# A change to a kernel

A Trainium2 kernel in raw Bass. Each change is traced through the code before it is run; then its result is given, and at the end why.

## The inputs

From the reference program:

~~~python
kernel_name = 'mk_gnn_resnorm_d4_gnn_r16_31a1ea'
~~~

The reference program's inputs, by name, type and shape:

~~~text
x: float32 [3125, 64]
src: int32 [103125]
dst: int32 [103125]
edge_attr_16: float32 [103125, 16]
edge_type_16: int32 [103125]
edge_type_4: int32 [103125]
edge_weight1: float32 [103125, 1]
L0_gnn_We: float32 [16, 64]
L0_gnn_be: float32 [64]
L0_gnn_W1: float32 [64, 64]
L0_gnn_b1: float32 [64]
L0_gnn_W2: float32 [64, 64]
L0_gnn_b2: float32 [64]
L1_gnn_We1: float32 [64, 128]
L1_gnn_as_e1: float32 [8, 16]
L1_gnn_ad_e1: float32 [8, 16]
L1_gnn_b_e1: float32 [128]
L1_gnn_bn1_g: float32 [128]
L1_gnn_bn1_b: float32 [128]
L1_gnn_We2: float32 [128, 256]
L1_gnn_as_e2: float32 [8, 32]
L1_gnn_ad_e2: float32 [8, 32]
L1_gnn_b_e2: float32 [32]
L1_gnn_Wd1: float32 [32, 128]
L1_gnn_as_d1: float32 [8, 16]
L1_gnn_ad_d1: float32 [8, 16]
L1_gnn_b_d1: float32 [128]
L1_gnn_bn2_g: float32 [128]
L1_gnn_bn2_b: float32 [128]
L1_gnn_Wd2: float32 [128, 512]
L1_gnn_as_d2: float32 [8, 64]
L1_gnn_ad_d2: float32 [8, 64]
L1_gnn_b_d2: float32 [64]
L2_gnn_W: float32 [4, 64, 64]
L2_gnn_b: float32 [4, 64]
L2_gnn_w_ih: float32 [192, 64]
L2_gnn_w_hh: float32 [192, 64]
L2_gnn_b_ih: float32 [192]
L2_gnn_b_hh: float32 [192]
L3_gnn_weight: float32 [16, 64, 64]
~~~

## The kernel

This version passes the check below. Parts that the changes do not touch are left out, as marked.

~~~python
from contextlib import ExitStack
import concourse.bass as bass
from concourse import mybir
ALU = mybir.AluOpType
ACT = mybir.ActivationFunctionType
# ... lines 6 to 15 stand in the diff
K = 13
NG = NT // K
R = 8 * K
BIG = 1.0e30
CHP = [(c, min(512, NP - c)) for c in range(0, NP, 512)]
CHUNKS = [(0, 4), (4, 4), (8, 4), (12, 1)]
NC_ = len(CHUNKS)
class Sig:
    def __init__(self, sem, step=1):
        self.sem, self.step, self.sent, self.taken = sem, step, 0, 0
    def one(self):
        self.sent += self.step
        return self.sem, self.step
    def now(self):
        return self.sem, self.sent
    def next(self):
        self.taken += self.step
        return self.sem, self.taken
def build(nc, I, out):
    with ExitStack() as ctx:
        ctx.enter_context(nc.allow_non_contiguous_dma(reason="bias columns"))
        v, a, t, g, s = nc.vector, nc.scalar, nc.tensor, nc.gpsimd, nc.sync
        def sb(name, shape, dt=F32):
            return ctx.enter_context(nc.sbuf_tensor(name, shape, dt))
        def sig(name):
            return Sig(ctx.enter_context(nc.semaphore(name)))
        def dsig(name):
            return Sig(ctx.enter_context(nc.semaphore(name)), 16)
        def dram(name, shape, dt=F32):
            return nc.dram_tensor(name, shape, dt).ap()
        ps = [ctx.enter_context(nc.psum_tensor(f"ps{i}", [128, 512], F32)) for i in range(8)]
        V, A, T = sig("dve_done"), sig("act_done"), sig("pe_done")
        t2v, t2a, a2v = sig("pe_for_dve"), sig("pe_for_act"), sig("act_for_dve")
        const = sig("pool_consts")
        ident = sb("ident", [128, 128])
        iota = sb("iota", [128, 128])
        ones = sb("ones", [1, 128])
        srcT = sb("srcT_s", [128, NT], I32)
        dstT = sb("dstT_s", [128, NT], I32)
        rel = sb("rel", [128, NT])
        ns = sb("ns", [SP, SL])
        ne = sb("ne", [SP, SL])
        first = sb("first", [SP, 1], I32)
        start = sb("start", [128, NB], I32)
        xn = sb("xn", [128, NB, D])
        pool = sb("pool", [128, NP + 1600 + 17150])
        xT = pool[:, 0:NP]
        wl = pool[:, NP:NP + 1600]
        arena = pool[:, NP + 1600:NP + 18750]
# ... lines 65 to 77 stand in the diff
        hmT = cst[0:8, 32:32 + R]
        hx = {16: cst[0:8, 160:288], 32: cst[0:8, 288:544], 64: cst[0:8, 544:1056]}
        sel = {32: cst[:, 1056:1088], 64: cst[:, 1088:1152]}
        small = sb("small", [128, 256])
        nsx = sb("nsx", [R, 2, 129])
        pnx = sb("pnx", [R, 2, 128])
        eqf = sb("eqf", [R, 2, 128])
        dr = sb("dr", [R, 2, 130], I32)
# ... lines 86 to 88 left out
        lm = sb("lm", [R, 16])
        cf = sb("cf", [8, 2, K + 1])
        rrow = sb("rrow", [8, K])
        gxs = sb("gxs", [8, 2, K])
        gex = sb("gex", [128, 2, 4, K])
        junk = sb("junk", [R, K])
        cfc = sb("cfc", [R, 1])
# ... lines 96 to 101 stand in the diff
        cb = arena[0:SP, 3000:3016]
        ws = arena[0:SP, 8000:8000 + SL]
        sf, sa_, sb_ = (arena[0:SP, 5000 + SL * j:5000 + SL * (j + 1)] for j in range(3))
        wv = wsT[:, :].rearrange("p (q c) -> p c q", c=7)
# ... lines 106 to 111 stand in the diff
        def barrier():
            for e in (v, a, t, g, s):
                for x in (V, A, T):
                    if x.sent:
                        e.wait_ge(*x.now())
                for x in (t2v, t2a, a2v):
                    if x.sent:
                        e.wait_ge(*x.now())
# ... lines 120 to 122 left out
        def vector_scan(dst, src, back, init):
            v.wait_ge(*V.now())
            if back:
                v.tensor_tensor_scan(out=rv(dst), data0=rv(ne[:, :]), data1=rv(src), initial=init,
                                     op0=ALU.mult, op1=ALU.add).then_inc(*V.one())
            else:
                v.tensor_tensor_scan(out=dst, data0=ns[:, :], data1=src, initial=init,
                                     op0=ALU.mult, op1=ALU.add).then_inc(*V.one())
        def vector_carry(ends, back):
# ... lines 132 to 140 left out
            if back:
                v.tensor_tensor_scan(out=rv(cr[:, 0:SP - 1]), data0=rv(frow[0:1, 1, 1:SP]), data1=rv(er[:, 1:SP]),
                                     initial=0.0, op0=ALU.mult, op1=ALU.add).then_inc(*V.one())
            else:
                v.tensor_tensor_scan(out=cr[:, 1:SP], data0=frow[0:1, 0, 0:SP - 1], data1=er[:, 0:SP - 1],
                                     initial=0.0, op0=ALU.mult, op1=ALU.add).then_inc(*V.one())
# ... lines 147 to 150 left out
        def vector_prep():
# ... lines 152 to 190 left out
            v.tensor_tensor(out=ws, in0=sb_, in1=sf, op=ALU.mult).then_inc(*V.one())
# ... lines 192 to 194 left out
            for c0, m in ((0, 4), (4, 3)):
                v.wait_ge(*t2v.next())
                v.tensor_copy(wv[:, c0:c0 + m, :],
                              ps[c0 // 4][:, 0:SP * m].rearrange("p (c q) -> p c q", q=SP)).then_inc(*V.one())
            v.wait_ge(trow_in.sem, 16)
            v.tensor_tensor(out=whole, in0=ti[:, 0, :], in1=ti[:, 1, :], op=ALU.is_equal).then_inc(*V.one())
            v.wait_ge(*V.now())
            v.tensor_tensor(out=cont, in0=ti[:, 0, :], in1=ti[:, 2, :], op=ALU.is_equal).then_inc(*V.one())
            for o in (cont, whole):
                v.wait_ge(*V.now())
# ... lines 205 to 210 stand in the diff
            for i, (lo, hi) in enumerate(HALVES):
                mm = t.matmul(ps[i][:, 0:hi - lo], ones[0:1, 0:128], brow[:, lo:hi], start=True, stop=True)
            mm.then_inc(*t2v.one())
            t.wait_ge(*mark["cb"])
            for k in range(2):
                mm = t.transpose(ps[2][0:8, SP * k:SP * (k + 1)], cb[:, 8 * k:8 * k + 8], ident[0:SP, 0:SP])
            mm.then_inc(*t2v.one())
            cmp_, cr = small[0:SP, 248:249], small[0:1, SP:2 * SP]
            for back in (False, True):
                t.wait_ge(*mark["ends", back])
                t.transpose(ps[5][0:1, 0:SP], cmp_, ident[0:SP, 0:SP]).then_inc(*t2v.one())
                t.wait_ge(*mark["carried", back])
                t.transpose(ps[6][0:SP, 0:1], cr, ident[0:1, 0:1]).then_inc(*t2v.one())
            t.wait_ge(*mark["ws"])
            for c0, m in ((0, 4), (4, 3)):
                for c in range(c0, c0 + m):
                    mm = t.transpose(ps[c0 // 4][:, SP * (c - c0):SP * (c - c0) + SP],
                                     ws[:, 128 * c:128 * c + 128], ident[0:SP, 0:SP])
                mm.then_inc(*t2v.one())
        def gpsimd_prep():
            g.memset(ident[:, :], 0.0).then_inc(*const.one())
            g.iota(iota[:, :], [[1, 128]], base=0, channel_multiplier=0,
                   allow_small_or_imprecise_dtypes=True).then_inc(*const.one())
# ... lines 234 to 239 stand in the diff
            s.dma_start(cst[:, :], I["cst"][:, :]).then_inc(*lists.one())
            s.dma_start(dstS, I["dstS"][:, :]).then_inc(*lists.one())
            s.dma_start(xn[:, :, :], I["x"].rearrange("(b p) f -> p b f", p=128)).then_inc(*lists.one())
            s.dma_start(xT[0:D, :], I["xT"][:, :]).then_inc(*lists.one())
            s.dma_start(srcS, I["srcS"][:, :]).then_inc(*srcs_in.one())
            s.dma_start(ti.rearrange("h a t -> h (a t)"),
                        I["trow"].rearrange("a t -> (a t)").partition_broadcast(8)).then_inc(*trow_in.one())
            s.wait_ge(*mark["zeros"])
            s.dma_start(edge_d.rearrange("(p j) h -> p (j h)", p=128),
# ... lines 249 to 256 stand in the diff
            _, vals = nc.values_load_multi_w_load_instructions(
                dstT[0:1, s0:s0 + n], engines=[mybir.EngineType.DVE], min_val=0, max_val=N,
                skip_runtime_bounds_check_because="dstT is clamped to 0..N when it is loaded")
            return vals[gi * K - s0:gi * K - s0 + K]
        def vector_add_windows(gi, FA, o, added):
            regs = vector_windows(gi)
            for c, (k0, m) in enumerate(CHUNKS):
                bk = (NC_ * gi + c) % 6
                v.wait_ge(o["mm"].sem, NC_ * gi + c + 1)
                for i in range(m):
# ... lines 267 to 270 left out
                    add = v.tensor_tensor(out=win, in0=win, in1=ps[bk][0:FA, 128 * i:128 * i + 128], op=ALU.add)
                    add.then_inc(*(added.one() if i == m - 1 else V.one()))
        def gpsimd_gather(table, idx, gb, arrived, o):
            for gi in range(NG):
                b = gi % 2
                if gi >= 2:
                    g.wait_ge(o["mm"].sem, NC_ * (gi - 1))
                for k in range(K):
                    c = gi * K + k
                    g.indirect_dma_start(
                        out=gb[b][:, k, :], out_offset=None, in_=table,
                        in_offset=bass.IndirectOffsetOnAxis(ap=idx[:, c:c + 1], axis=0)).then_inc(*arrived[b].one())
# ... lines 283 to 285 left out
                v.wait_ge(o["mm"].sem, NC_ * (gi - 1))
# ... lines 287 to 289 left out
        def tensor_products(gi, msg, oh, FA, o, added):
            b = gi % 2
            for c, (k0, m) in enumerate(CHUNKS):
# ... lines 293 to 295 left out
                for i in range(m):
                    mm = t.matmul(ps[u % 6][0:FA, 128 * i:128 * i + 128], msg[:, k0 + i, :], oh[b][:, k0 + i, :],
# ... lines 298 to 340 left out
        def tensor_to_T():
            t.wait_ge(*mark["normed"])
            for j, b0 in enumerate(range(0, NB, 4)):
# ... lines 344 to 346 left out
                for b in range(b0, b0 + nb):
                    mm = t.transpose(ps[j % 4][0:D, 128 * (b - b0):128 * (b - b0) + 128], xn[:, b, :], ident[:, :])
# ... lines 349 to 356 left out
        def tensor_add_transposed(src):
            for j, b0 in enumerate(range(0, NB, 8)):
                nb = min(8, NB - b0)
                for b in range(b0, b0 + nb):
                    mm = t.transpose(ps[j % 4][:, D * (b - b0):D * (b - b0) + D], src[0:D, 128 * b:128 * b + 128],
                                     ident[0:D, 0:D])
                mm.then_inc(*t2v.one())
# ... lines 364 to 373 left out
        eam = sig("l0_edge_mm")
        o_m = 2 * K * 64 + 2 * K * 128
        mb = [arena[:, o_m + j * K * 65:o_m + (j + 1) * K * 65].rearrange("p (k f) -> p k f", f=65) for j in range(2)]
        o_e = o_m + 2 * K * 65
        ea = [arena[0:17, o_e + j * K * 128:o_e + (j + 1) * K * 128] for j in range(2)]
        deg, cum, onz = acc[64:65, 0:NP], xT[64:65, :], arena[64:65, 0:NP]
        gb0, oh0 = pass_buffers(64)
# ... lines 381 to 386 stand in the diff
            for gi in range(NG):
                b = gi % 2
                vector_onehot(gi, oh0, o_l0)
# ... lines 390 to 393 left out
                v.tensor_tensor(out=gb0[b][:, 0:8, :], in0=gb0[b][:, 0:8, :],
                                in1=ps[6][:, :].rearrange("p (k f) -> p k f", f=64), op=ALU.add).then_inc(*V.one())
                v.tensor_tensor(out=gb0[b][:, 8:K, :], in0=gb0[b][:, 8:K, :],
# ... lines 397 to 402 stand in the diff
        def scalar_l0():
            a.wait_ge(*mark["l0_ready"])
            for gi in range(NG):
                b = gi % 2
                if gi >= 2:
                    a.wait_ge(o_l0["mm"].sem, NC_ * (gi - 1))
                a.wait_ge(*mark["l0_pre", gi])
                a.activation(mb[b][:, :, 0:64], gb0[b], ACT.Relu).then_inc(*o_l0["msg"].one())
        def tensor_l0():
            t.wait_ge(*w0.now())
            for gi in range(NG):
# ... lines 414 to 417 left out
                for k in range(K):
                    mm = t.matmul(ps[6 + k // 8][:, 64 * (k % 8):64 * (k % 8) + 64], ea[b][:, 128 * k:128 * k + 128],
                                  We, start=True, stop=True)
                mm.then_inc(*eam.one())
# ... lines 422 to 424 left out
        def sync_l0():
            s.dma_start(We[0:16, :], I["L0_gnn_We"][:, :]).then_inc(*w0.one())
            s.dma_start(We[16:17, :], I["L0_gnn_be"].unsqueeze(0)).then_inc(*w0.one())
            s.dma_start(W1, I["L0_gnn_W1"][:, :]).then_inc(*w0.one())
            s.dma_start(W2, I["L0_gnn_W2"][:, :]).then_inc(*w0.one())
            s.dma_start(b1, I["L0_gnn_b1"].unsqueeze(1)).then_inc(*w0.one())
            s.dma_start(b2, I["L0_gnn_b2"].unsqueeze(0)).then_inc(*w0.one())
            s.wait_ge(*mark["l0_ready"])
            s.wait_ge(*zeroed.now())
            for gi in range(NG):
                b = gi % 2
# ... lines 436 to 441 stand in the diff
            gpsimd_gather(I["x"], srcT, gb0, arrived_l0, o_l0)
        vector_l0()
        scalar_l0()
# ... lines 445 to 447 left out
        def vector_l0_end():
# ... lines 449 to 451 left out
            v.tensor_tensor_scan(out=cum, data0=onz, data1=deg, initial=0.0, op0=ALU.mult,
                                 op1=ALU.add).then_inc(*V.one())
            v.wait_ge(*V.now())
            v.tensor_tensor(out=cum, in0=cum, in1=deg, op=ALU.subtract).then_inc(*V.one())
            mark["cum"] = V.now()
# ... lines 457 to 462 stand in the diff
                v.tensor_tensor(out=xn[:, b0:b0 + nb, :], in0=xn[:, b0:b0 + nb, :],
                                in1=ps[2 + j % 2][:, 0:D * nb].rearrange("p (b f) -> p b f", f=D),
                                op=ALU.add).then_inc(*V.one())
                mark["mlp", j] = V.now()
        def scalar_l0_end():
            for i, (c, w) in enumerate(CHP):
                a.wait_ge(*t2a.next())
                a.activation(xT[0:D, c:c + w], ps[i % 2][0:D, 0:w], ACT.Gelu, bias=b1).then_inc(*A.one())
                mark["gelu", i] = A.now()
        def tensor_l0_end():
            t.wait_ge(*mark["cum"])
            for b in range(NB):
                mm = t.matmul(ps[7][:, b:b + 1], cum[:, 128 * b:128 * b + 128], onz[:, 0:1], start=True, stop=True)
            mm.then_inc(*t2v.one())
            t.wait_ge(*mark["start"])
            for i, (c, w) in enumerate(CHP):
                if i >= 2:
                    t.wait_ge(*mark["gelu", i - 2])
                t.matmul(ps[i % 2][0:D, 0:w], W1, acc[0:D, c:c + w], start=True, stop=True).then_inc(*t2a.one())
            t.wait_ge(*mark["gelu", len(CHP) - 1])
            for j, b0 in enumerate(range(0, NB, 8)):
# ... lines 484 to 486 left out
                for b in range(b0, b0 + nb):
                    o = ps[2 + j % 2][:, D * (b - b0):D * (b - b0) + D]
                    t.matmul(o, xT[0:D, 128 * b:128 * b + 128], W2, start=True, stop=False)
                    mm = t.matmul(o, ones[0:1, 0:128], b2, start=False, stop=True)
# ... lines 491 to 506 left out
        def gat(name, kin, C, W_in, as_in, ad_in, dst):
# ... lines 508 to 608 left out
            def tensor_table():
                t.wait_ge(gat_w.sem, w0_ + 48)
                t.wait_ge(*mark["wa"])
                for b in range(NB):
                    mm = t.matmul(ps[4][:, 16 * b:16 * b + 16], xT[0:kin, 128 * b:128 * b + 128], wa,
# ... lines 614 to 623 left out
                for n in range(16):
# ... lines 625 to 627 left out
                    for c in range(c0, c0 + m):
                        mm = t.transpose(ps[n % 4][:, SP * (c - c0):SP * (c - c0) + SP],
                                         ed[:, 128 * c:128 * c + 128, h], ident[0:SP, 0:SP])
                    mm.then_inc(*(t2a if n % 2 else t2v).one())
                for n in range(12, 16):
                    t.wait_ge(*mark["sd", n])
            def gpsimd_table():
# ... lines 635 to 638 left out
                for b in range(NB):
                    rows = min(128, N - 128 * b)
                    g.indirect_dma_start(
                        out=edge_d, out_offset=bass.IndirectOffsetOnAxis(ap=start[0:rows, b:b + 1], axis=0),
                        in_=sdn[0:rows, b, :], in_offset=None).then_inc(*gat_sc.one())
# ... lines 644 to 649 stand in the diff
            scalar_table()
            tensor_table()
            sync_table()
            gpsimd_table()
# ... lines 654 to 662 left out
            def vector_flags(gi):
# ... lines 664 to 666 left out
                v.tensor_tensor(out=nsx[:, b, 0:128], in0=dr[:, b, 1:129], in1=dr[:, b, 0:128],
                                op=ALU.is_equal).then_inc(*V.one())
# ... lines 669 to 673 left out
            def vector_chain(gi):
# ... lines 675 to 680 left out
                r0 = rrow[:, :]
# ... lines 682 to 714 left out
                v.tensor_tensor_scan(out=c0[:, 1:K + 1], data0=whole[:, gi * K:gi * K + K], data1=ps[7][0:8, 0:K],
                                     initial=c1[:, K:K + 1], op0=ALU.add, op1=ALU.max).then_inc(*V.one())
# ... lines 717 to 801 left out
            def tensor_chain(gi):
                b = gi % 2
                r0 = rrow[:, :]
# ... lines 805 to 814 left out
                for j in range(2):
                    mm = t.matmul(ps[7][0:8, 16 * j:16 * j + K], lm[:, 8 * j:8 * j + 8], kmask, start=True, stop=True)
# ... lines 817 to 823 left out
                for i in range(na):
                    mm = t.matmul(ps[7][:, 128 + 16 * i:128 + 16 * i + K], hx[C][:, 128 * i:128 * i + 128],
# ... lines 826 to 830 left out
            def tensor_tile(gi, k):
                tile, b3 = gi * K + k, gi % 3
                fb, db, do = banks(tile)
                if k == 0:
                    t.wait_ge(*wready.next())
                ring = 6 if na < 4 else 2
                if tile >= ring:
                    t.wait_ge(tile_add.sem, ta0 + tile - ring + 1)
# ... lines 839 to 844 left out
            def tensor_pass():
                for gi in range(NG + 1):
                    chain = tensor_chain(gi) if gi < NG else iter(())
                    for k in range(K):
                        next(chain, 0)
                        if gi:
                            tensor_tile(gi - 1, k)
            def gpsimd_pass():
# ... lines 853 to 858 stand in the diff
                        g.wait_ge(tile_mm.sem, tm0 + K * (gi - 2))
                    for k in range(K):
                        c = gi * K + k
# ... lines 862 to 867 stand in the diff
                for gi in range(NG):
                    b = gi % 2
                    if gi >= 2:
                        s.wait_ge(sd_used.sem, su0 + gi - 1)
                        s.wait_ge(*mark["flags", gi - 2])
                    s.dma_start(dr[:, b, :], I["dstR"][gi, :, :]).then_inc(*lists_g[b].one())
                    s.dma_start(sdl[:, b, :], sdt_d[:, R * gi:R * gi + R]).then_inc(*lists_g[b].one())
            for gi in range(NG):
                mark["logit", gi] = (logit.sem, logit.sent + gi + 1)
                mark["flags", gi] = (leaky.sem, leaky.sent + gi + 1)
# ... lines 878 to 883 left out
            def vector_divide():
                v.wait_ge(*tile_add.now())
                v.tensor_scalar(accD[:, 0:NP], accD[:, 0:NP], 1e-16, None, ALU.add).then_inc(*V.one())
# ... lines 887 to 905 left out
            def tensor_divide():
# ... lines 907 to 918 left out
                for j, (c, w_) in enumerate(CHP):
                    if j >= 2:
                        t.wait_ge(*mark["mean", j - 2])
                    for i in range(na):
                        mm = t.matmul(ps[4 + j % 2][0:C, 0:w_], sel[C], acc4[:, i, c:c + w_], start=(i == 0),
# ... lines 924 to 934 left out
        def batchnorm(b_in, g_in, bb_in):
# ... lines 936 to 941 left out
            def vector_bn():
# ... lines 943 to 967 left out
                v.memset(xT[:, N:NP], 0.0).then_inc(*V.one())
# ... lines 969 to 976 left out
            barrier()
        L = "L1_gnn_"
        gat("a", 64, 16, I[L + "We1"], I[L + "as_e1"], I[L + "ad_e1"], None)
        batchnorm(I[L + "b_e1"], I[L + "bn1_g"], I[L + "bn1_b"])
        gat("b", 128, 32, I[L + "We2"], I[L + "as_e2"], I[L + "ad_e2"], (xT, I[L + "b_e2"]))
        gat("c", 32, 16, I[L + "Wd1"], I[L + "as_d1"], I[L + "ad_d1"], None)
        batchnorm(I[L + "b_d1"], I[L + "bn2_g"], I[L + "bn2_b"])
        gat("d", 128, 64, I[L + "Wd2"], I[L + "as_d2"], I[L + "ad_d2"], (xT, I[L + "b_d2"]))
        vector_add_transposed()
# ... lines 986 to 1015 stand in the diff
            return [arena[:, j * width:(j + 1) * width] for j in range(4)]
        def bank_of(b, i, per):
            return 4 + (per * b + i) % 4
        def vector_block(b, width, per, base):
            hb, j = block_buffers(width), b % 4
            for i, c in enumerate(range(0, width, 512)):
                if (b + i) % 2:
                    v.wait_ge(*t2v.next())
                    if b >= 4:
                        v.wait_ge(tb4[j].sem, base[j] + 16 * (b // 4))
                    w = min(512, width - c)
                    v.tensor_copy(hb[j][:, c:c + w], ps[bank_of(b, i, per)][:, 0:w]).then_inc(*V.one())
                    mark["blk", b, i] = V.now()
        def scalar_block(b, width, per, base):
            hb, j = block_buffers(width), b % 4
            for i, c in enumerate(range(0, width, 512)):
                if not (b + i) % 2:
                    a.wait_ge(*t2a.next())
                    if b >= 4:
                        a.wait_ge(tb4[j].sem, base[j] + 16 * (b // 4))
                    w = min(512, width - c)
                    a.activation(hb[j][:, c:c + w], ps[bank_of(b, i, per)][:, 0:w], ACT.Copy).then_inc(*A.one())
                    mark["blk", b, i] = A.now()
        def tensor_block(b, wts, kin, width, per):
            for i, c in enumerate(range(0, width, 512)):
                w = min(512, width - c)
                n = per * b + i
                if n >= 4:
                    t.wait_ge(*mark["blk", (n - 4) // per, (n - 4) % per])
                t.matmul(ps[bank_of(b, i, per)][:, 0:w], xT[0:kin, 128 * b:128 * b + 128], wts[:, c:c + w], start=True,
                         stop=True).then_inc(*(t2v if (b + i) % 2 else t2a).one())
        def sync_block(b, tb, width, per):
            for i in range(per):
                s.wait_ge(*mark["blk", b, i])
            s.dma_start(tb[128 * b:128 * b + 128, :], block_buffers(width)[b % 4]).then_inc(*tb4[b % 4].one())
# ... lines 1051 to 1083 left out
        def tensor_gate(i):
# ... lines 1085 to 1090 left out
            for q, o in ((0, prz[0:D, 0:w]), (1, prz[0:D, 256:256 + w])):
                t.matmul(o, wih[:, 64 * q:64 * q + 64], x, start=True, stop=False)
                mm = t.matmul(o, whh[:, 64 * q:64 * q + 64], h, start=False, stop=True)
# ... lines 1094 to 1096 left out
        def table_stage(tb, wts, kin, width, per):
            base = [x.sent for x in tb4]
            for b in range(NB):
                vector_block(b, width, per, base)
            for b in range(NB):
                scalar_block(b, width, per, base)
            for b in range(NB):
                tensor_block(b, wts, kin, width, per)
            for b in range(NB):
                sync_block(b, tb, width, per)
# ... lines 1107 to 1134 left out
        def edge_pass(name, tb, idx, weigh):
            gb, oh = pass_buffers(D)
            o, added, arrived = pass_signals(name)
            vector_step_pass(o, added, arrived, oh, gb, weigh)
            tensor_step_pass(o, added, arrived, oh, gb, weigh)
            for x in tb4:
# ... lines 1141 to 1159 stand in the diff
                    tensor_gate(i + 1)
# ... lines 1161 to 1182 stand in the diff
        norm_and_transpose()
        barrier()
        w3 = wl[0:D, 0:1024]
        w3_in = dsig("w3_in")
        s.dma_start(w3, I["L3_W"][:, :]).then_inc(*w3_in.one())
        t.wait_ge(*w3_in.now())
        tb = dram("t3", (NP, 1024))
        table_stage(tb, w3, D, 1024, 2)
        barrier()
        edge_pass("l3", tb, idx16, True)
        v.tensor_scalar(acc[0:D, 0:NP], acc[0:D, 0:NP], 0.0, None, ALU.max).then_inc(*V.one())
# ... lines 1194 to 1204 left out
def kernel(**inputs):
# ... lines 1206 to 1210 left out
    arr = {}
    def pad(v, n, fill=0):
        return np.concatenate([v, np.full((n - v.shape[0],) + v.shape[1:], fill, v.dtype)])
# ... lines 1214 to 1227 left out
        cst[f // c, o + f] = 1
    f = np.arange(128)
    cst[f, 1056 + f % 32] = 1
# ... lines 1231 to 1236 stand in the diff
    d = np.concatenate([np.full(1, -1, a["dst"].dtype), pad(a["dst"], SP * SL + 1, N)])
    arr["dstS"] = np.stack([d[p * SL:p * SL + SL + 2] for p in range(SP)])
    arr["srcS"] = pad(a["src"], SP * SL).reshape(SP, SL)
    arr["x"] = pad(a["x"], NP)
    arr["xT"] = arr["x"].T
    ea = pad(a["edge_attr_16"], NT * 128).T
    arr["eaT"] = np.concatenate([ea, np.ones((1, NT * 128), ea.dtype)])
# ... lines 1244 to 1252 left out
    arr = {"i_" + k: np.ascontiguousarray(v) for k, v in arr.items()}
# ... lines 1254 to 1259 left out
~~~

## The check

Each version is built for the chip and then run in the instruction-level simulator with its race detector on. The run must end, and the outputs must be finite and agree with the reference within bounds. A version can fail by a data race, a semaphore race, a deadlock, NaN or inf, wrong values, a read of memory that it has not written, or a refusal by the build. The simulator fills memory that was never written with NaN and refuses most reads of bytes that still belong to an earlier tile. The race detector takes semaphore waits and drains, with what follows from them, as order. Queue order serves between TensorE's matmuls and transposes, except in the row-tile case below; on another engine it does not order a compute instruction's write after an earlier compute instruction's read, whatever the distance. It also counts as data races, when nothing orders them, two engines on one PSUM bank and 32-partition quadrant, reads included; two matmuls from different row tiles of one tiling mode into one bank and quadrant; and two Pool instructions in which different Q7 cores both read or both write the same 16 partitions, the cores being counted from each operand's start partition. A wait on an engine's compute instruction covers its earlier compute instructions. Most reads of SBUF or PSUM bytes last written under another tensor's name are refused, padding included.

## Change 1, to the kernel above

~~~diff
--- before.py
+++ after.py
@@ -6,10 +6,13 @@
 AX = mybir.AxisListType.X
 F32 = mybir.dt.float32
 I32 = mybir.dt.int32
+BF16 = mybir.dt.bfloat16
 N, E, D = 3125, 103125, 64
 NB = 25
 NP = NB * 128
 ACW = NP + 128
+NS = 31
+HALF = 50
 NT = 806
 NTP = 812
 SP, SL = 116, 896
@@ -65,13 +68,14 @@
         ACC = sb("ACC", [128, 8 * SL + 8 * NTP])
         acc4 = ACC[:, 0:4 * ACW].rearrange("p (i n) -> p i n", i=4)
         acc = acc4[:, 0, :]
-        accD = sb("accD", [8, ACW])
+        accw = sb("accD", [128, ACW])
+        accD = accw[0:8, :]
         wsT = sb("wsT", [128, NTP])
         sdn = sb("sdn", [128, NB, 8])
         ssn = sb("ssn", [128, NB, 8])
-        idx4 = acc4[:, 1, 0:NT].bitcast(I32)
-        idx16 = acc4[:, 1, NT:2 * NT].bitcast(I32)
-        ew = acc4[:, 1, 2 * NT:3 * NT]
+        gates = acc4[0:D, 1, 0:1536]
+        idx16 = acc4[:, 1, 1536:1536 + NT].bitcast(I32)
+        ew = acc4[:, 1, 1536 + NT:1536 + 2 * NT]
         trow = sb("trow_s", [8, 3, NT])
         cst = sb("cst_s", [128, 1216])
         hmask, kmask = cst[0:R, 0:8], cst[0:R, 8:8 + K]
@@ -96,6 +100,10 @@
         onec = sb("onec", [128, 1])
         cfl = sb("cfl", [SP, 2])
         frow = sb("frow", [8, 2, SP])
+        node = sb("node", [128, NB], I32)
+        relS = sb("relS", [128, NS + 1])
+        winS = sb("winS", [1, NS + 1], I32)
+        first2 = sb("first2", [128, NB], I32)
         dstS = arena[0:SP, 0:SL + 2].bitcast(I32)
         srcS = arena[0:SP, 4000:4000 + SL].bitcast(I32)
         brow = arena[0:1, 2000:2000 + NT]
@@ -106,6 +114,24 @@
         ti = trow[:, :, :].bitcast(I32)
         cont, whole = trow[:, 0, :], trow[:, 1, :]
         edge_d = dram("edge_d", (SP * SL, 8))
+        cnt_d = dram("cnt_d", (NS << 21, 1), BF16)
+        cnt4 = cnt_d.rearrange("(b p j c) o -> b p (j c o)", b=NS, p=128, c=128)
+        key_d = dram("key_d", (SP, SL))
+        flag_d = dram("flag_d", (4096, 1))
+        cidx = arena[:, 10100:10100 + NT].bitcast(I32)
+        cmul = arena[:, 10910:10910 + NT]
+        cval = arena[:, 11720:11720 + 403].bitcast(BF16)
+        keyT = arena[:, 12130:12130 + NT]
+        et4 = arena[:, 12940:12940 + NT].bitcast(I32)
+        ctmp = arena[:, 13750:13750 + NT].bitcast(I32)
+        ctil = arena[:, 14560:14560 + NT].bitcast(I32)
+        et4S = arena[0:SP, 15370:15370 + SL].bitcast(I32)
+        krow = [arena[:, 12940 + j * 1664:12940 + (j + 1) * 1664] for j in range(2)]
+        zero = arena[:, 16270:17070].bitcast(BF16)
+        types_in, key_out = dsig("types_in"), dsig("key_out")
+        krow_in = [dsig("krow0_in"), dsig("krow1_in")]
+        filled, flag0, flagged, counted = dsig("cnt_filled"), dsig("flag_zeroed"), dsig("flagged"), dsig("counted")
+        counted_ready = sig("counts_ready")
         lists, srcs_in, trow_in = dsig("lists_in"), dsig("srcS_in"), dsig("trow_in")
         zeroed = dsig("edge_d_zeroed")
         mark = {}
@@ -205,6 +231,70 @@
                 v.tensor_scalar(o, o, -1.0, BIG, ALU.add, ALU.mult).then_inc(*V.one())
             v.tensor_copy(acc[0:D, 0:NP], xT[0:D, :]).then_inc(*V.one())
             v.wait_ge(*const.now())
+        def vector_keys():
+            v.wait_ge(types_in.sem, 32)
+            d3 = dstS[:, 1:SL + 1].rearrange("p (c e) -> p c e", e=128)
+            k3 = sf.rearrange("p (c e) -> p c e", e=128)
+            v.tensor_tensor(out=k3, in0=d3, in1=d3[:, :, 0:1].to_broadcast([SP, 7, 128]),
+                            op=ALU.subtract).then_inc(*V.one())
+            v.scalar_tensor_tensor(out=sa_, in0=srcS, scalar=4.0, in1=et4S, op0=ALU.mult,
+                                   op1=ALU.add).then_inc(*V.one())
+            v.wait_ge(*V.now())
+            v.scalar_tensor_tensor(out=sf, in0=sf, scalar=12800.0, in1=sa_, op0=ALU.mult,
+                                   op1=ALU.add).then_inc(*V.one())
+            mark["keys"] = V.now()
+            v.scalar_tensor_tensor(out=keyT, in0=srcT[:, :], scalar=4.0, in1=et4, op0=ALU.mult,
+                                   op1=ALU.add).then_inc(*V.one())
+            v.wait_ge(*V.now())
+            v.scalar_tensor_tensor(out=keyT, in0=rel[:, :], scalar=12800.0, in1=keyT, op0=ALU.mult,
+                                   op1=ALU.add).then_inc(*V.one())
+            v.tensor_scalar(cidx, srcT[:, :], 7, None, ALU.logical_shift_right).then_inc(*V.one())
+            v.wait_ge(*V.now())
+            v.scalar_tensor_tensor(out=cidx, in0=et4, scalar=25.0, in1=cidx, op0=ALU.mult,
+                                   op1=ALU.add).then_inc(*V.one())
+            v.tensor_scalar(ctmp, srcT[:, :], 127, 7, ALU.bitwise_and, ALU.logical_shift_left).then_inc(*V.one())
+            v.wait_ge(*V.now())
+            v.tensor_tensor(out=cidx, in0=cidx, in1=ctmp, op=ALU.bitwise_or).then_inc(*V.one())
+            v.wait_ge(*V.now())
+            v.tensor_scalar(cidx, cidx, 7, None, ALU.logical_shift_left).then_inc(*V.one())
+            v.tensor_tensor(out=ctil, in0=ctil, in1=dstT[:, :], op=ALU.add).then_inc(*V.one())
+            v.wait_ge(*V.now())
+            v.tensor_scalar(ctmp, ctil, 127, None, ALU.bitwise_and).then_inc(*V.one())
+            v.tensor_scalar(ctil, ctil, 7, 21, ALU.logical_shift_right, ALU.logical_shift_left).then_inc(*V.one())
+            v.wait_ge(*V.now())
+            v.tensor_tensor(out=cidx, in0=cidx, in1=ctmp, op=ALU.bitwise_or).then_inc(*V.one())
+            v.wait_ge(*V.now())
+            v.tensor_tensor(out=cidx, in0=cidx, in1=ctil, op=ALU.bitwise_or).then_inc(*V.one())
+            v.memset(zero, 0.0).then_inc(*V.one())
+            mark["cidx"] = V.now()
+        def sync_keys():
+            s.dma_start(et4, I["et4T"][:, :]).then_inc(*types_in.one())
+            s.dma_start(et4S, I["et4S"][:, :]).then_inc(*types_in.one())
+            s.wait_ge(*mark["keys"])
+            s.dma_start(key_d, sf).then_inc(*key_out.one())
+            s.wait_ge(*mark["zeros"])
+            s.dma_start(flag_d.rearrange("(p j) o -> p (j o)", p=128), ACC[:, 8 * SL:8 * SL + 32]).then_inc(*flag0.one())
+        def vector_multiplicity(gi):
+            b = gi % 2
+            v.wait_ge(krow_in[b].sem, 16 * (gi // 2 + 1))
+            for k in range(K):
+                c = gi * K + k
+                v.scalar_tensor_tensor(out=krow[b][:, 128 * k:128 * k + 128], in0=krow[b][:, 128 * k:128 * k + 128],
+                                       scalar=keyT[:, c:c + 1], in1=onec[:, 0:1].to_broadcast([128, 128]),
+                                       op0=ALU.is_equal, op1=ALU.mult, accum_out=cmul[:, c:c + 1]).then_inc(*V.one())
+            mark["cmul", gi] = V.now()
+        def sync_multiplicity(gi):
+            b = gi % 2
+            if gi == 0:
+                s.wait_ge(*key_out.now())
+                s.wait_ge(*mark["cidx"])
+            if gi >= 2:
+                s.wait_ge(*mark["cmul", gi - 2])
+            row = key_d.rearrange("p j -> (p j)")[gi * K * 128:(gi + 1) * K * 128]
+            s.dma_start(krow[b], row.partition_broadcast(128)).then_inc(*krow_in[b].one())
+            if gi % 2 == 0:
+                s.dma_start(cnt4[gi // 2][:, 0:2 * HALF * 128].rearrange("p (r c) -> p r c", r=8),
+                            zero.unsqueeze(1).to_broadcast([128, 8, 1600])).then_inc(*filled.one())
         def tensor_prep():
             t.wait_ge(*const.now())
             t.wait_ge(*mark["brow"])
@@ -234,6 +324,8 @@
             g.wait_ge(*const.now())
             g.affine_select(out=ident[:, :], in_=ident[:, :], compare_op=ALU.not_equal, fill=1.0,
                             base=0, pattern=[[-1, 128]], channel_multiplier=1).then_inc(*const.one())
+            g.iota(ctil, [[1, NT]], base=0, channel_multiplier=0).then_inc(*const.one())
+            g.iota(node[:, :], [[128, NB]], base=0, channel_multiplier=1).then_inc(*const.one())
         def sync_prep():
             s.dma_start(srcT[:, :], I["srcT"][:, :]).then_inc(*lists.one())
             s.dma_start(dstT[:, :], I["dstT"][:, :]).then_inc(*lists.one())
@@ -249,8 +341,10 @@
                         ACC[:, 8 * SL:8 * SL + NTP * 8]).then_inc(*zeroed.one())
         gpsimd_prep()
         vector_prep()
+        vector_keys()
         tensor_prep()
         sync_prep()
+        sync_keys()
         def vector_windows(gi):
             s0 = gi * K // 4 * 4
             n = min(16, NT - s0)
@@ -381,6 +475,7 @@
         o_l0, added_l0, arrived_l0 = pass_signals("l0")
         def vector_l0():
             v.wait_ge(*V.now())
+            v.wait_ge(*key_out.now())
             for j in range(2):
                 v.memset(mb[j][:, :, 64:65], 1.0).then_inc(*V.one())
             mark["l0_ready"] = V.now()
@@ -397,6 +492,7 @@
                                 in1=ps[7][:, 0:64 * (K - 8)].rearrange("p (k f) -> p k f", f=64),
                                 op=ALU.add).then_inc(*V.one())
                 mark["l0_pre", gi] = V.now()
+                vector_multiplicity(gi)
                 if gi:
                     vector_add_windows(gi - 1, 65, o_l0, added_l0)
             vector_add_windows(NG - 1, 65, o_l0, added_l0)
@@ -436,6 +532,7 @@
                 if gi >= 2:
                     s.wait_ge(eam.sem, gi - 1)
                 s.dma_start(ea[b], I["eaT"][:, gi * K * 128:(gi + 1) * K * 128]).then_inc(*ea_in[b].one())
+                sync_multiplicity(gi)
         def gpsimd_l0():
             g.wait_ge(*lists.now())
             g.wait_ge(*mark["l0_ready"])
@@ -457,6 +554,12 @@
             v.wait_ge(*t2v.next())
             v.tensor_copy(start[:, :], ps[7][:, 0:NB]).then_inc(*V.one())
             mark["start"] = V.now()
+            v.wait_ge(*V.now())
+            v.tensor_scalar(first2[:, :], start[:, :], 7, None, ALU.logical_shift_right).then_inc(*V.one())
+            v.tensor_copy(cval, cmul).then_inc(*counted_ready.one())
+            v.wait_ge(*V.now())
+            v.tensor_tensor(out=node[:, :], in0=node[:, :], in1=first2[:, :], op=ALU.add).then_inc(*V.one())
+            mark["fslot"] = V.now()
             for j, b0 in enumerate(range(0, NB, 8)):
                 nb = min(8, NB - b0)
                 v.wait_ge(*t2v.next())
@@ -644,6 +747,16 @@
                 g.indirect_dma_start(out=ini, out_offset=None, in_=dtb,
                                      in_offset=bass.IndirectOffsetOnAxis(ap=first[:, 0:1], axis=0)
                                      ).then_inc(*gat_sc.one())
+                if name != "a":
+                    return
+                g.wait_ge(*flag0.now())
+                g.wait_ge(*mark["fslot"])
+                for b in range(NB):
+                    g.indirect_dma_start(
+                        out=flag_d, out_offset=bass.IndirectOffsetOnAxis(ap=node[:, b:b + 1], axis=0),
+                        in_=onec[:, 0:1], in_offset=None).then_inc(*flagged.one())
+                g.wait_ge(*counted_ready.now())
+                g.wait_ge(*filled.now())
             mark["sd_pe"] = (t2v.sem, t2v.sent + 1 + NB // 2 + 8)
             mark["sd_pe_a"] = (t2a.sem, t2a.sent + (NB + 1) // 2 + 8)
             vector_table()
@@ -853,6 +966,9 @@
                 for j in range(4):
                     g.wait_ge(*tab[j].now())
                 g.wait_ge(*mark["sums_zero"])
+                stage = "abcd".index(name)
+                if stage == 3:
+                    g.wait_ge(*counted.now())
                 for gi in range(NG):
                     b3 = gi % 3
                     if gi >= 3:
@@ -862,6 +978,12 @@
                         g.indirect_dma_start(
                             out=gb[b3][:, k, :], out_offset=None, in_=ht,
                             in_offset=bass.IndirectOffsetOnAxis(ap=srcT[:, c:c + 1], axis=0)).then_inc(*gat_g[b3].one())
+                    if stage < 3:
+                        u = stage * NG + gi
+                        for c in range(u * 13 // 3, (u + 1) * 13 // 3):
+                            g.indirect_dma_start(
+                                out=cnt_d, out_offset=bass.IndirectOffsetOnAxis(ap=cidx[:, c:c + 1], axis=0),
+                                in_=cval[:, c:c + 1], in_offset=None).then_inc(*counted.one())
             def sync_pass():
                 s.wait_ge(*gat_sd.now())
                 s.wait_ge(*mark["sums_zero"])
@@ -986,30 +1108,65 @@
         tensor_add_transposed(xT)
         norm_and_transpose()
         barrier()
-        idx_in, w2 = dsig("idx_in"), dsig("w2_in")
-        for dst_, src_ in ((ew, "ewT"), (idx4, "et4T"), (idx16, "et16T")):
+        idx_in, w2, flag_in = dsig("idx_in"), dsig("w2_in"), dsig("flag_in")
+        for dst_, src_ in ((ew, "ewT"), (idx16, "et16T")):
             s.dma_start(dst_, I[src_][:, :]).then_inc(*idx_in.one())
         wc = wl[0:D + 1, 0:256]
         wih, whh = wl[0:D, 256:448], wl[0:D, 448:640]
         bih, bhh, brz = wl[0:D, 640:643], wl[0:D, 643:646], wl[0:D, 646:648]
-        r_, z_, n_ = (arena[0:D, 4200 + 512 * j:4200 + 512 * (j + 1)].rearrange("p (a c) -> p a c", a=2)
-                      for j in range(3))
+        r_, z_, n_ = (gates[:, 512 * j:512 * (j + 1)].rearrange("p (a c) -> p a c", a=2) for j in range(3))
         NCOL = (NB + 1) // 2
-        s.dma_start(wc[0:D, :], I["L2_W"][:, :]).then_inc(*w2.one())
-        s.dma_start(wc[D:D + 1, :], I["L2_gnn_b"].rearrange("t e -> (t e)").unsqueeze(0)).then_inc(*w2.one())
-        s.dma_start(wih, I["L2_wih"][:, :]).then_inc(*w2.one())
-        s.dma_start(whh, I["L2_whh"][:, :]).then_inc(*w2.one())
-        s.dma_start(bih, I["L2_bih"][:, :]).then_inc(*w2.one())
-        s.dma_start(bhh, I["L2_bhh"][:, :]).then_inc(*w2.one())
-        v.wait_ge(*idx_in.now())
-        v.scalar_tensor_tensor(out=idx4, in0=srcT[:, :], scalar=4.0, in1=idx4, op0=ALU.mult,
-                               op1=ALU.add).then_inc(*V.one())
-        v.scalar_tensor_tensor(out=idx16, in0=srcT[:, :], scalar=16.0, in1=idx16, op0=ALU.mult,
-                               op1=ALU.add).then_inc(*V.one())
-        v.wait_ge(*w2.now())
-        v.memset(xT[D:D + 1, :], 1.0).then_inc(*V.one())
-        v.tensor_tensor(out=brz, in0=bih[:, 0:2], in1=bhh[:, 0:2], op=ALU.add).then_inc(*V.one())
-        mark["w2"] = V.now()
+        frs, nrow, orow = (arena[0:1, 4096 * j:4096 * (j + 1)] for j in range(3))
+        table = arena[:, 0:9600].bitcast(BF16).rearrange("p (b t k f) -> p b t k f", t=4, k=3, f=D)
+        rest = [arena[:, 9600 + 256 * j:9856 + 256 * j] for j in range(2)]
+        hot = [arena[:, 10112 + 128 * j:10240 + 128 * j] for j in range(2)]
+        ysum = [arena[:, 10368 + 64 * j:10432 + 64 * j] for j in range(2)]
+        ring = [x.bitcast(BF16).rearrange("p (j c) -> p j c", c=128) for x in (
+            arena[:, 10550:13750], arena[:, 13750:16950], ACC[:, 2 * ACW:2 * ACW + 3200],
+            ACC[:, 2 * ACW + 3200:2 * ACW + 6400], accw[:, 0:3200])]
+        NR = len(ring)
+        cnt_in = [dsig(f"cnt{j}_in") for j in range(NR)]
+        half_mm, y_sum, merge_mm, win_add = sig("half_mm"), sig("slot_sum"), sig("merge_mm"), sig("window_add")
+        def sync_l2_prep():
+            s.dma_start(wc[0:D, :], I["L2_W"][:, :]).then_inc(*w2.one())
+            s.dma_start(wc[D:D + 1, :], I["L2_gnn_b"].rearrange("t e -> (t e)").unsqueeze(0)).then_inc(*w2.one())
+            s.dma_start(wih, I["L2_wih"][:, :]).then_inc(*w2.one())
+            s.dma_start(whh, I["L2_whh"][:, :]).then_inc(*w2.one())
+            s.dma_start(bih, I["L2_bih"][:, :]).then_inc(*w2.one())
+            s.dma_start(bhh, I["L2_bhh"][:, :]).then_inc(*w2.one())
+            s.wait_ge(*flagged.now())
+            s.dma_start(frs, flag_d.rearrange("s o -> o s")).then_inc(*flag_in.one())
+        def vector_l2_prep():
+            v.wait_ge(*idx_in.now())
+            v.scalar_tensor_tensor(out=idx16, in0=srcT[:, :], scalar=16.0, in1=idx16, op0=ALU.mult,
+                                   op1=ALU.add).then_inc(*V.one())
+            v.wait_ge(*w2.now())
+            v.memset(xT[D:D + 1, :], 1.0).then_inc(*V.one())
+            v.tensor_tensor(out=brz, in0=bih[:, 0:2], in1=bhh[:, 0:2], op=ALU.add).then_inc(*V.one())
+            v.memset(orow, 1.0).then_inc(*V.one())
+            v.wait_ge(*flag_in.now())
+            v.wait_ge(*V.now())
+            v.tensor_tensor_scan(out=nrow, data0=orow, data1=frs, initial=-1.0, op0=ALU.mult,
+                                 op1=ALU.add).then_inc(*V.one())
+            v.wait_ge(*V.now())
+            v.tensor_copy(winS[:, 0:NS], nrow.rearrange("o (b c) -> o b c", c=128)[:, 0:NS, 0]).then_inc(*V.one())
+            mark["nrow"] = V.now()
+            v.wait_ge(*t2v.next())
+            v.tensor_copy(relS[:, 0:NS], ps[7][:, 0:NS]).then_inc(*V.one())
+            v.wait_ge(*V.now())
+            v.tensor_tensor(out=relS[:, 0:NS], in0=relS[:, 0:NS], in1=ps[6][:, 0:NS], op=ALU.subtract).then_inc(*V.one())
+            mark["relS"] = V.now()
+        def tensor_l2_prep():
+            t.wait_ge(*mark["nrow"])
+            for b in range(NS):
+                t.matmul(ps[7][:, b:b + 1], nrow[:, 128 * b:128 * b + 128], orow[:, 0:1], start=True, stop=True)
+            mm = t.matmul(ps[6][:, 0:NS], ones[0:1, 0:128], nrow.rearrange("o (b c) -> o b c", c=128)[:, 0:NS, 0],
+                          start=True, stop=True)
+            mm.then_inc(*t2v.one())
+            t.wait_ge(*mark["relS"])
+        sync_l2_prep()
+        vector_l2_prep()
+        tensor_l2_prep()
         barrier()
         tb4 = [dsig(f"table_out{j}") for j in range(4)]
         def block_buffers(width):
@@ -1141,19 +1298,112 @@
                 g.wait_ge(*x.now())
             g.wait_ge(*mark["step_ready"])
             gpsimd_gather(tb.rearrange("n (t e) -> (n t) e", e=D), idx, gb, arrived, o)
-        def vector_gates(last, base):
+        row_mm, row_high, row_rest = sig("row_mm"), sig("row_high"), sig("row_rest")
+        row_mid, row_low = sig("row_mid"), sig("row_low")
+        def tensor_row(r0, b):
+            if b >= 4:
+                t.wait_ge(row_rest.sem, r0 + b - 3)
+            t.matmul(ps[4 + b % 4][:, 0:256], xT[0:D + 1, 128 * b:128 * b + 128], wc, start=True,
+                     stop=True).then_inc(*row_mm.one())
+        def scalar_row_high(r0, b):
+            a.wait_ge(row_mm.sem, r0 + b + 1)
+            a.activation(table[:, b, :, 0, :], ps[4 + b % 4][:, 0:256].rearrange("p (t f) -> p t f", f=D),
+                         ACT.Copy).then_inc(*row_high.one())
+        def vector_row_rest(r0, b):
+            if b >= 2:
+                v.wait_ge(row_low.sem, r0 + b - 1)
+            v.wait_ge(row_high.sem, r0 + b + 1)
+            v.tensor_tensor(out=rest[b % 2].rearrange("p (t f) -> p t f", f=D),
+                            in0=ps[4 + b % 4][:, 0:256].rearrange("p (t f) -> p t f", f=D),
+                            in1=table[:, b, :, 0, :], op=ALU.subtract).then_inc(*row_rest.one())
+        def scalar_row_mid(r0, b):
+            a.wait_ge(row_rest.sem, r0 + b + 1)
+            a.activation(table[:, b, :, 1, :], rest[b % 2].rearrange("p (t f) -> p t f", f=D),
+                         ACT.Copy).then_inc(*row_mid.one())
+        def vector_row_low(r0, b):
+            v.wait_ge(row_mid.sem, r0 + b + 1)
+            v.tensor_tensor(out=table[:, b, :, 2, :], in0=rest[b % 2].rearrange("p (t f) -> p t f", f=D),
+                            in1=table[:, b, :, 1, :], op=ALU.subtract).then_inc(*row_low.one())
+        def sync_counts(stp):
+            if stp == 0:
+                s.wait_ge(*counted.now())
+            for q in range(2 * NS):
+                u = 2 * NS * stp + q
+                if u >= NR:
+                    s.wait_ge(half_mm.sem, u - NR + 1)
+                s.dma_start(ring[u % NR],
+                            cnt4[q // 2][:, (q % 2) * HALF * 128:(q % 2 + 1) * HALF * 128].rearrange(
+                                "p (j c) -> p j c", c=128)).then_inc(*cnt_in[u % NR].one())
+        def tensor_merge(stp, b):
+            m = NS * stp + b
+            t.wait_ge(y_sum.sem, m + 1)
+            if b >= 2:
+                t.wait_ge(win_add.sem, m - 1)
+            t.matmul(ps[2 + b % 2][0:D, 0:128], ysum[b % 2], hot[b % 2], start=True, stop=True).then_inc(*merge_mm.one())
+        def tensor_counts(stp):
+            t.wait_ge(row_low.sem, NB * (stp + 1))
+            for b in range(NS):
+                if b >= 2:
+                    t.wait_ge(y_sum.sem, NS * stp + b - 1)
+                for h in range(2):
+                    u = 2 * (NS * stp + b) + h
+                    t.wait_ge(cnt_in[u % NR].sem, 16 * (u // NR + 1))
+                    for i in range(HALF):
+                        j = HALF * h + i
+                        mm = t.matmul(ps[b % 2][:, 0:192], ring[u % NR][:, i, :],
+                                      table[:, j % NB, j // NB, :, :].rearrange("p k f -> p (k f)"),
+                                      start=(j == 0), stop=(j == 2 * HALF - 1))
+                    mm.then_inc(*half_mm.one())
+                    if h == 0 and b:
+                        tensor_merge(stp, b - 1)
+            tensor_merge(stp, NS - 1)
+        def vector_window(stp, b, reg):
+            v.wait_ge(merge_mm.sem, NS * stp + b + 1)
+            if win_add.sent:
+                v.wait_ge(*win_add.now())
+            w = acc[0:D, bass.ds(reg, 128)]
+            v.tensor_tensor(out=w, in0=w, in1=ps[2 + b % 2][0:D, 0:128], op=ALU.add).then_inc(*win_add.one())
+        def vector_counts(stp):
+            v.memset(acc[0:D, :], 0.0).then_inc(*V.one())
+            v.wait_ge(*V.now())
+            for b in range(NS + 1):
+                if b < NS:
+                    if b >= 2:
+                        v.wait_ge(merge_mm.sem, NS * stp + b - 1)
+                    v.tensor_tensor(out=hot[b % 2], in0=iota[:, :], in1=relS[:, b:b + 1].to_broadcast([128, 128]),
+                                    op=ALU.is_equal).then_inc(*V.one())
+                    v.wait_ge(half_mm.sem, 2 * (NS * stp + b + 1))
+                    v.tensor_reduce(out=ysum[b % 2], in_=ps[b % 2][:, 0:192].rearrange("p (k f) -> p f k", k=3),
+                                    axis=AX, op=ALU.add).then_inc(*y_sum.one())
+                if b % 16 == 1:
+                    n = min(16, NS - b + 1)
+                    _, regs = nc.values_load_multi_w_load_instructions(
+                        winS[0:1, b - 1:b - 1 + n], engines=[mybir.EngineType.DVE], min_val=0, max_val=NP,
+                        skip_runtime_bounds_check_because="node numbers of slots, counted up from 0")
+                if b:
+                    vector_window(stp, b - 1, regs[(b - 1) % 16])
+            mark["sums"] = win_add.now()
+        def vector_gates(last, r0):
             for i in range(NCOL):
                 vector_gate(i)
                 if not last:
+                    for b in range(max(2 * i - 2, 0), min(2 * i, NB)):
+                        vector_row_low(r0, b)
                     for b in range(2 * i, min(2 * i + 2, NB)):
-                        vector_block(b, 256, 1, base)
-        def scalar_gates(last, base):
+                        vector_row_rest(r0, b)
+            if not last:
+                for b in range(2 * NCOL - 2, NB):
+                    vector_row_low(r0, b)
+        def scalar_gates(last, r0):
             for i in range(NCOL):
                 scalar_gate(i)
                 if not last:
                     for b in range(2 * i, min(2 * i + 2, NB)):
-                        scalar_block(b, 256, 1, base)
-        def tensor_gates(last):
+                        scalar_row_high(r0, b)
+                    for b in range(2 * i, min(2 * i + 2, NB)):
+                        scalar_row_mid(r0, b)
+        def tensor_gates(last, r0):
+            t.wait_ge(*mark["sums"])
             tensor_gate(0)
             for i in range(NCOL):
                 if i + 1 < NCOL:
@@ -1161,22 +1411,31 @@
                 if not last:
                     t.wait_ge(*mark["h", i])
                     for b in range(2 * i, min(2 * i + 2, NB)):
-                        tensor_block(b, wc, D + 1, 256, 1)
-        tb = dram("t2_0", (NP, 256))
-        table_stage(tb, wc, D + 1, 256, 1)
+                        tensor_row(r0, b)
+        def vector_first_table():
+            for b in range(NB + 1):
+                if b:
+                    vector_row_low(0, b - 1)
+                if b < NB:
+                    vector_row_rest(0, b)
+        def scalar_first_table():
+            for b in range(NB):
+                scalar_row_high(0, b)
+                scalar_row_mid(0, b)
+        def tensor_first_table():
+            for b in range(NB):
+                tensor_row(0, b)
+        vector_first_table()
+        scalar_first_table()
+        tensor_first_table()
         for stp in range(5):
-            barrier()
-            edge_pass(f"s{stp}", tb, idx4, False)
-            barrier()
-            last = stp == 4
-            base = [x.sent for x in tb4]
-            vector_gates(last, base)
-            scalar_gates(last, base)
-            tensor_gates(last)
-            if not last:
-                tb = dram(f"t2_{stp + 1}", (NP, 256))
-                for b in range(NB):
-                    sync_block(b, tb, 256, 1)
+            last, r0 = stp == 4, NB * (stp + 1)
+            vector_counts(stp)
+            tensor_counts(stp)
+            sync_counts(stp)
+            vector_gates(last, r0)
+            scalar_gates(last, r0)
+            tensor_gates(last, r0)
         barrier()
         vector_add_transposed()
         tensor_add_transposed(xT)
@@ -1231,6 +1490,7 @@
     cst[f, 1088 + f % 64] = 1
     arr["cst"] = cst
     arr["dstT"] = lay_t(a["dst"], N)
+    arr["et4S"] = pad(a["edge_type_4"], SP * SL).reshape(SP, SL)
     arr["et4T"] = lay_t(a["edge_type_4"])
     arr["et16T"] = lay_t(a["edge_type_16"])
     arr["ewT"] = lay_t(a["edge_weight1"][:, 0])
~~~

### Trace

Step 1. Hunks in order.
- Constants: BF16, NS=31, HALF=50.
- `accD` becomes rows 0:8 of `accw` [128, 3328]. The gate buffers move into `acc4[:, 1]` as `gates`, and `idx16` and `ew` shift within it; `idx4` goes.
- New `node`, `relS`, `winS`, `first2`; DRAM `cnt_d`, `key_d`, `flag_d`; arena views from 10100 to 17070; new semaphores.
- `vector_keys`, `sync_keys`, `vector_multiplicity`, `sync_multiplicity`; two Pool iotas.
- L0: a wait on `key_out` and the multiplicity calls. L0 end: `first2`, `cval`, `node`.
- gat: flag scatters in table "a", count scatters in stages a to c, a `counted` wait in d.
- L2: slot scan, split bf16 table (banks 4 to 7), count matmuls (banks 0, 1), merge (banks 2, 3), five-deep ring, new gate loops.
- Host: `et4S`.

Step 2. Space. `accD` was [8, ACW], and a small tile already reserves its bytes on every partition, so `accw` adds nothing. The four new tiles add about 456 B. The `idx16`/`ew` end is 1536+1612=3148, under 3328. The ACC ring ends at 6656+6400=13056, under 13664. `accw[:, 0:3200]` fits.

Step 3. Do the new arena views overlap L0 buffers? `o_m`=4992, `o_e`=6682 and `ea` ends at 10010, while `cidx` starts at 10100. `krow` covers 12940 to 16268, over `et4`, `ctmp`, `ctil` and `et4S`. The first `krow` DMA waits on `mark["cidx"]`, after all their readers. `zero` at 16270 is clear of it.

Step 4. Indices. Slot = tile + dst, at most 805+3125=3930, and 3930>>7=30, so NS=31 suffices. `cidx` = block<<21 | (src&127)<<14 | (25·et+src>>7)<<7 | slot&127. Values above 2^24 come only from shifts and ors, which are exact; the arithmetic parts stay small. Keys reach about 128·12800=1.6M, exact in fp32. Padding is N, 0, 0 on both layouts.

Step 5. Multiplicity. `krow_in` 16·(gi//2+1) matches one DMA per parity trip. Reuse waits on `mark["cmul", gi-2]`. Fills occur at even gi: 31 of them, each 12800 elements = 8·1600. `cval` holds 806 bf16 in 403 words, and its copy follows a V wait after the last `accum_out`. Duplicates of one key in a tile write the same count, so whichever lands gives the same value.

Step 6. Scatter counts. u runs from 0 to 185 and the ranges cover 0 to 805. Before these, g waits `counted_ready` and `filled`; `sync_l0` precedes gat in the trace, so `filled.now()` is 496. Stage d waits `counted`, so the later `orow` memset over `cidx` and `cval` bytes is ordered through stage d's gathers. Whether unseen gat buffers in a to c touch 10100 to 12123 is in omitted lines.

Step 7. `flag_d`: 128·32=4096 zeros are read from `ACC[:, 8 * SL:8 * SL + 32]`, i.e. columns 7168 to 7199, by a sync DMA signalling `flag0`. Who waits for `flag0`? It is a new name, so only printed lines can: `g.wait_ge(*flag0.now())` in `gpsimd_table`, after all that table's `gat_sc` scatters and the `ini` gather. `barrier()` covers V, A, T, t2v, t2a and a2v, no DMA. `s.wait_ge(*zeroed.now())` covers a different, earlier DMA.

Step 8. Who next writes columns 7168 to 7199? ACC is sized `8 * SL + 8 * NTP`. Table "a" transposes `ed[:, 128 * c:128 * c + 128, h]` into `ps[n % 4]` for n in 0..15, and Vector and Scalar copy them out under `mark["sd", n]`. The destination line is omitted, but a [128, 8·NTP] edge-ordered result matches exactly the part after 8·SL. If it is there, its first head overwrites the zero source. The chain into those copies runs edge scatter (`gat_sc`), edge load, scans, transposes. Every scatter in it is issued by g before its `flag0` wait, so no wait on `flag0` stands in this chain. The Trainium skill states that DMA completion is not FIFO per issuing engine, so later `eaT` loads on sync do not prove that this read finished. That is a DMA read against an engine write with no wait on `flag0` found between them.

Step 9. Flag scan. Node n's first slot is n+(start>>7), strictly increasing, at most about 3199+806=4005, below 4096. The scan starts at -1 and gives the node of each slot. `relS` stays under 128. `tensor_l2_prep` signals t2v once, after both banks, and Vector takes it once. The subtract has one PSUM input, which is legal.

Step 10. Ring and counts. u=0..4 go free after `counted`; u=5 waits half_mm≥1; the last, u=309, waits 305. `cnt_in` asks 16·(u//5+1). Each load is 50·128 bf16 = 3200 words. At b=2 Tensor waits y_sum≥1 before reusing bank 0. The merge for b=30 waits win_add≥29. `hot` at b=2 waits merge_mm≥1. Register loads occur at b=1 (16 values) and b=17 (15), covering 0 to 30. Windows chain through `win_add`, and the acc memset is waited.

Step 11. Table and gate loops. For i=0 Vector issues rests 0 and 1; Scalar then finishes mids 0 and 1 and reaches gate 1; Vector's gate 1 comes after those rests, so there is no cycle. At i=12 lows are 22 and 23 with rest 24, and low 24 follows. Rest b waits row_low r0+b-1, already issued. tensor_row b=4 waits rest 0, which itself followed high 0, so the bank is free of both. The table has 25·4·3·64=19200 bf16 = 9600 words. `tensor_counts` waits row_low≥25(stp+1), matching 25 per round.

Step 12. Weighing. The numbers, shapes and semaphore counts agree. The one open place is the `flag0` DMA source: its only wait stands on Pool, late in table "a", while the zero region appears to be rewritten by Vector or Scalar in that same table. The exact destination is unseen, and so is whether the detector credits queue order to DMAs. The forecast is a data race on the ACC zero columns; a pass remains possible if that destination lies elsewhere.

Verdict before the run: it fails with a data race (chance of passing: 50 in 100).

### Result

The version passed the check. It also gave the right result on a Trainium2 chip.

## Why change 1 passed

A near version failed with a data race:

~~~text
RaceCondition: Single-core race (core 0)
WRITE(small) without proper synchronization with prior op WRITE(small) which is DVE instruction #65, but this WRITE is only synchronized with DVE instructions through #61.
[cut]
~~~

From that version to this one:

~~~diff
--- before.py
+++ after.py
@@ -274,5 +274,5 @@
             s.dma_start(key_d, sf).then_inc(*key_out.one())
             s.wait_ge(*mark["zeros"])
-            s.dma_start(flag_d.rearrange("(p j) o -> p (j o)", p=128), ACC[:, 0:32]).then_inc(*flag0.one())
+            s.dma_start(flag_d.rearrange("(p j) o -> p (j o)", p=128), ACC[:, 8 * SL:8 * SL + 32]).then_inc(*flag0.one())
         def vector_multiplicity(gi):
             b = gi % 2
@@ -280,5 +280,5 @@
             for k in range(K):
                 c = gi * K + k
-                v.scalar_tensor_tensor(out=small[:, 128:256], in0=krow[b][:, 128 * k:128 * k + 128],
+                v.scalar_tensor_tensor(out=krow[b][:, 128 * k:128 * k + 128], in0=krow[b][:, 128 * k:128 * k + 128],
                                        scalar=keyT[:, c:c + 1], in1=onec[:, 0:1].to_broadcast([128, 128]),
                                        op0=ALU.is_equal, op1=ALU.mult, accum_out=cmul[:, c:c + 1]).then_inc(*V.one())
~~~

The easiest place to break is the run of 13 `v.scalar_tensor_tensor` instructions in `vector_multiplicity`, which have no wait between them. Each must write a full 128-column product, although only `accum_out=cmul[:, c:c + 1]` is wanted.

The near version sent all of these products to `small[:, 128:256]`. Its message names a WRITE(small) against the prior WRITE(small) of DVE instruction #65, synchronized only through #61. The pair is likely two neighbouring trips of this loop, since the message does not print the second instruction. The rule, from the message and the check text, is that Vector queue order alone does not order two writes of the same bytes.

The passing line writes `out=krow[b][:, 128 * k:128 * k + 128]`. For k = 0, 1 and 12 these are columns 0:128, 128:256 and 1536:1664, so they are disjoint. Each instruction overwrites only its own input, element for element, and `cmul` gets a different column each time.

The destroyed row is not needed again. The next load into that buffer waits on `mark["cmul", gi - 2]`, and its readers wait on `krow_in[b]` at 16·(gi//2+1). The simulator and the chip both gave the right result for this form. The near version on a chip is not run. The repair also moves the zero source of `flag_d` from `ACC[:, 0:32]` to `ACC[:, 8 * SL:8 * SL + 32]`; the message names only `small`, so it says nothing about that line.

The trace in hindsight. The forecast was wrong. Step 8 turned a guess into the finding. It placed the table "a" head copies over `ACC[:, 8 * SL:8 * SL + 32]` because a size matched, and no printed line gives that destination. The pass shows that no race was reported there, but not which ordering or address is responsible. What the print supported was an unresolved question, too weak for a forecast of a data race.

Step 5 checked the row loads and waits of `vector_multiplicity` but never its `out=` operand, which is the real risk there. Thirteen unwaited Vector writes needed disjoint outputs, and `128 * k:128 * k + 128` shows that they have them.

Step 3 also left a reuse unvisited: `sf` at 5000:5896 is still read by the `key_d` DMA when L0 claims `mb` from 4992. The added `v.wait_ge(*key_out.now())` before `mark["l0_ready"]` closes it. The recounted numbers for the ring, slots and semaphores hold.

To carry over. When a change adds a loop of Vector instructions kept only for their `accum_out`, check where the unwanted full output goes: without a wait or an explicit drain between them, each needs its own bytes.
